# A change to a kernel

A Trainium2 kernel in raw Bass. Each change is traced through the code before it is run; then its result is given, and at the end why.

## The inputs

From the reference program:

~~~python
kernel_name = 'mk_macaron_d1_jaxref_r8_4761d8'
_drawn_inputs = setup_inputs
def setup_inputs(seed: int=0):
    np.random.seed(seed)
    _w = jnp.asarray
    def _L0_attn_setup():
        import jax, jax.numpy as jnp
        import numpy as np
        B, S, D = (2, 256, 256)
        H = 16
        HD = D // H
        key = jax.random.key(seed)
        ks = jax.random.split(key, 6)
        s = 1.0 / np.sqrt(D)
        return {'inputs': jax.random.normal(ks[0], (B, S, D), dtype=jnp.float32), 'w_q': jax.random.normal(ks[1], (D, D), dtype=jnp.float32) * s, 'w_k': jax.random.normal(ks[2], (D, D), dtype=jnp.float32) * s, 'w_v': jax.random.normal(ks[3], (D, D), dtype=jnp.float32) * s, 'w_o': jax.random.normal(ks[4], (D, D), dtype=jnp.float32) * s, 'b_o': jax.random.normal(ks[5], (D,), dtype=jnp.float32) * 0.02}
    _L0_attn_in = _L0_attn_setup()
    def _L0_ffn_setup():
        import jax, jax.numpy as jnp
        import numpy as np
        NUM_EXPERTS = 8
        TOP_K = 2
        key = jax.random.key(seed)
        ks = jax.random.split(key, 5)
        B, L, D, H = (2, 256, 256, 512)
        return {'layer_input': jax.random.normal(ks[0], (B, L, D), jnp.float32), 'router_weight': jax.random.normal(ks[1], (NUM_EXPERTS, D), jnp.float32) * 0.02, 'w_in': jax.random.normal(ks[2], (NUM_EXPERTS, 2 * H, D), jnp.float32) * 0.02, 'w_out': jax.random.normal(ks[3], (NUM_EXPERTS, D, H), jnp.float32) * 0.02, 'bias': jax.random.normal(ks[4], (D,), jnp.float32) * 0.02}
    _L0_ffn_in = _L0_ffn_setup()
    _d = {'L0_attn_inputs': _L0_attn_in['inputs'], 'L0_attn_w_q': _L0_attn_in['w_q'], 'L0_attn_w_k': _L0_attn_in['w_k'], 'L0_attn_w_v': _L0_attn_in['w_v'], 'L0_attn_w_o': _L0_attn_in['w_o'], 'L0_attn_b_o': _L0_attn_in['b_o'], 'L0_ffn_router_weight': _L0_ffn_in['router_weight'], 'L0_ffn_w_in': _L0_ffn_in['w_in'], 'L0_ffn_w_out': _L0_ffn_in['w_out'], 'L0_ffn_bias': _L0_ffn_in['bias']}
    _x0 = _d['L0_attn_inputs']
    _d['L0_attn_inputs'] = jax.random.normal(jax.random.fold_in(jax.random.key(seed), 1), (4, 256, 256), dtype=_x0.dtype)
    del _x0
    return _d
def setup_inputs(seed=0):
    import zlib
    import numpy as np
    out = dict(_drawn_inputs(seed))
    spreads = {}
    factors = {'L0_attn_b_o': 2.732,
     'L0_ffn_router_weight': 3.912,
     'L0_ffn_w_in': 3.387,
     'L0_ffn_w_out': 3.394}
    for name, (base, spread) in spreads.items():
        noise = np.random.default_rng([zlib.crc32(name.encode()), seed]).standard_normal(out[name].shape)
        drawn = base * np.exp(spread * noise) if base else spread * noise
        out[name] = jnp.asarray(drawn.astype(out[name].dtype))
    for name, factor in factors.items():
        out[name] = (out[name] * factor).astype(out[name].dtype)
    return out
~~~

## The kernel

This version passes the check below. Parts that the changes do not touch are left out, as marked.

~~~python
from contextlib import ExitStack
import numpy as np
import concourse.bass as bass
from concourse import mybir
ALU = mybir.AluOpType
ACT = mybir.ActivationFunctionType
F32 = mybir.dt.float32
F16 = mybir.dt.float16
BF16 = mybir.dt.bfloat16
I32 = mybir.dt.int32
U32 = mybir.dt.uint32
F32R = mybir.dt.float32r
AX_X = mybir.AxisListType.X
P = 128
BATCH, SEQ, D = 4, 256, 256
T = BATCH * SEQ
TILES = T // P
DK = D // P
# ... lines 19 to 21 left out
HPC = P // HD
# ... lines 23 to 27 left out
LAST = 2
SCATTERED = BLOCKS - LAST
S_EVEN, S_ODD = (SCATTERED + 1) // 2, SCATTERED // 2
ACC_BANK = (7, 5, 3, 2)
PE_ROWS = (((1, 1), (2, 1), (3, 1), (3, 0)), ((1, 1), (2, 1), (3, 1)))
DVE_ROWS = tuple(tuple((i, k) for i in range(T // P // 2) for k in range(TOPK) if (i, k) not in rows) for rows in PE_ROWS)
PAIRS = TOPK * TILES
NEG = -1.0e30
AHEAD = 4
FULL = TOPK * T // P
PEELED = 7
LOOPED = (BLOCKS - 2 - PEELED) // 2
AFTER = PEELED + 2 * LOOPED
EARLY = 3
CONSTS = 24
IDENT_CONSTS = 3
KSLOTS = 2
P_SCALE = 2.0 ** 15
VBANK = (3, 5, 6, 5, 6, 5, 6, 5)
VALUES = {1: (0, 2), 2: (2, 4), 3: (4, 6), 4: (6, 8)}
THIRDS = {2: (0, 2), 3: (2, 4), 4: (4, 6), 5: (6, 8)}
VSLOTS = 4
# ... lines 50 to 56 stand in the diff
WARM_START, WARM_RANKS, WARM_PLAN, WARM_TURNED = 12, ((6, 5), (6, 5)), (10, 8), (4, 4)
WARM_END = 5
WARM_TURN = (5, 3)
WARM_LN = (5, 2, 1, 0)
WARM_LAST = (4, 4)
WARM_FINISH = (3, 2, 1)
TPAIRS = TILES // 2
EPS = 1e-5
def build(nc, x_in, wq_in, wk_in, wv_in, wo_in, bo_in, wr_in, win_in, wout_in, bias_in, out):
    with ExitStack() as ctx:
        def sb(name, shape, dt=F32):
            return ctx.enter_context(nc.sbuf_tensor(name, shape, dt))
        def sem(name):
            return ctx.enter_context(nc.semaphore(name))
        bank = [ctx.enter_context(nc.psum_tensor(f"bank{i}", [P, 512], F32)) for i in range(8)]
        gate_dram = nc.dram_tensor("gate_scratch", (TOPK * T, 1), F32, kind="Internal").ap()
        xn_dram = nc.dram_tensor("xn_scratch", (T, D), F32, kind="Internal").ap()
        y_dram = nc.dram_tensor("y_scratch", (TOPK * T + BLOCKS * P, D), F32, kind="Internal").ap()
        w_hi = sb("w_hi", [P, E, DK, 2 * H], F32R)
        with ExitStack() as room:
            w_raw = room.enter_context(nc.sbuf_tensor("w_raw", [P, E, DK, 2 * H], F32))
        w_lo = sb("w_lo", [P, E, DK, 2 * H], F32R)
        with ExitStack() as room:
            slot_hot = [room.enter_context(nc.sbuf_tensor(f"slot_hot{k}", [P, TILES, P], F32R)) for k in range(LAST)]
        with ExitStack() as room:
# ... lines 82 to 88 left out
            with ExitStack() as inner_room:
                k_head = [inner_room.enter_context(nc.sbuf_tensor(f"k_head{u}", [P, 2, 2, SEQ], F32R)) for u in range(KSLOTS)]
            xnT_late = room_sb("xnT_late", [P, DK, T])
            wq, wk, wv, wo = [room_sb(name, [P, DK, D]) for name in ("wq", "wk", "wv", "wo")]
        w_out = sb("w_out", [P, E, HK, D])
        ctxT = wv
        xT_hi = [sb(f"xT_hi{u}", [P, DK, P], F32R) for u in range(2)]
        xT_lo = [sb(f"xT_lo{u}", [P, DK, P], F32R) for u in range(2)]
        q_hi, q_lo = xT_hi, xT_lo
        with ExitStack() as room:
# ... lines 99 to 103 left out
            k_hi = room_sb("k_hi", [P, DK, SEQ], F32R)
            k_lo = room_sb("k_lo", [P, DK, SEQ], F32R)
        with ExitStack() as room:
            room_sb("block_place", [P, 2 * 2 * D + 2 * H])
            gT_hi = room_sb("gT_hi", [P, HK, P], F32R)
            gT_lo = room_sb("gT_lo", [P, HK, P], F32R)
            wo_hi = [room_sb(f"wo_hi{u}", [P, HK, D], F32R) for u in range(2)]
            wo_lo = room_sb("wo_lo", [P, HK, D], F32R)
            gated_last = [room_sb(f"gated_last{part}", [P, D], F32R) for part in range(2)]
        with ExitStack() as room:
            gated_before = [room_sb("gated_before0", [P, D], F32R), room_sb("y_place", [P, D]),
                            room_sb("gated_before1", [P, D], F32R)]
        gated_rows = [gated_before[0::2], gated_last]
        arena = sb("arena", [P, 2 * 2 * D + 2 * H + 2 * HK * P + 3 * HK * D + 2 * D])
# ... lines 118 to 127 left out
        xn, at = view(arena, 0, [TILES, D])
        xn_late = view(arena, at, [TILES, D])[0]
        xnT, at = view(arena, at, [DK, T])
# ... lines 131 to 135 left out
        for i in range(2):
            xb[i], at = view(arena, at, [D])
            y[i], at = view(arena, at, [D])
# ... lines 139 to 141 left out
        assert LAST + y_experts <= SCATTERED - FULL + 1 and LAST * TILES * P <= (SCATTERED - LAST * 2 - FULL + 1) * HK * D
        y_in = view(w_out_words, LAST * HK * D, [TILES, TOPK, D])[0]
        wr = sb("wr", [P, DK, E])
        bias_row = sb("bias_row", [P, D])
        bo = sb("bo", [P, D])
        ident = sb("ident", [P, P])
        ident_b = sb("ident_b", [P, P], BF16)
        neg_mask = sb("neg_mask", [P, P], BF16)
        before = sb("before", [P, P], F16)
# ... lines 151 to 161 left out
        x = sb("x", [P, TILES, D])
# ... lines 163 to 198 left out
        neg_max = [sb(f"neg_max{u}", [P, 2, 2]) for u in range(2)]
        row_sum = placed[:, :, :, :].rearrange("p k i e -> p (k i e)")\
            .rearrange("p (b q h) -> p b q h", b=BATCH, q=2)
# ... lines 202 to 271 left out
        k_lo_ready = sem("k_lo_ready")
        q_ready = sem("q_ready")
# ... lines 274 to 277 left out
        head_max_done = sem("head_max_done")
        head_probs_ready = sem("head_probs_ready")
        tail_probs_ready = sem("tail_probs_ready")
        high_ready = sem("high_ready")
        low_ready = sem("low_ready")
        pT_ready = [sem(f"pT_ready{u}") for u in range(2)]
        pv_done = sem("pv_done")
        inv_ready = sem("inv_ready")
        ctx_summed = sem("ctx_summed")
        ctx_ready = sem("ctx_ready")
        ctxT_done = sem("ctxT_done")
        ctxT_ready = sem("ctxT_ready")
        o_done = sem("o_done")
        attn_added = sem("attn_added")
        stats_done = sem("stats_done")
        block = ctx.enter_context(nc.Block())
        def logits_bank(t):
            return bank[LBANK[[t in tiles for tiles in GROUPS].index(True)]]
        def after_first(f, j, n):
            return f or not isinstance(j, int) or j >= n
        def y_bank(j):
            return 1 if isinstance(j, int) and j == BLOCKS - 1 else 6
# ... lines 300 to 305 stand in the diff
            step(0, False, True)
            for b in range(1, BATCH):
                step(b, True, True)
            step(BATCH, True, False)
        def steps_of(new):
            return range(HPAIRS if new else SLAG + 4)
        def bc(ap, axis, shape):
            return ap.unsqueeze(axis).to_broadcast(shape)
        x_rows = x_in.rearrange("b (j p) d -> p (b j) d", p=P)
        out_rows = out.rearrange("b (j p) d -> p (b j) d", p=P)
        xn_rows = xn_dram.rearrange("(p i) d -> p i d", p=P)
        gate_rows = gate_dram.rearrange("(p i k) o -> p i (k o)", p=P, k=TOPK)
        y_rows = y_dram[0:TOPK * T, :].rearrange("(p i k) d -> p i k d", p=P, k=TOPK)
        @block.sync
        def _(sp):
            for i in range(TPAIRS):
                rows = slice(2 * i, 2 * i + 2)
                sp.dma_start(x[:, rows, :], x_rows[:, rows, :]).then_inc(x_loaded[i], 16)
            sp.dma_start(wr[:, :, :], wr_in.rearrange("(k p) e -> p k e", p=P)).then_inc(router_loaded, 16)
            def load_w_out(e):
                sp.dma_start(w_out[:, e, :, :], wout_in[e].rearrange("(k p) n -> p k n", p=P)).then_inc(wout_loaded[e], 16)
            def pass_on_w_out():
# ... lines 328 to 347 left out
            def turn_parts(g):
                u = g % 2
                sp.wait_ge(low_ready, g * 2 + 2)
                if g > 1:
                    sp.wait_ge(pv_done, g * 2 - 2)
                sp.dma_start(pT[u][:, :, :], parts_of(g)[:, :, :, :].rearrange("p a t k -> p (a t k)"), transpose=True)\
                    .then_inc(pT_ready[u], 16)
            for f in range(2):
                if f:
                    for g in range(BATCH * HPAIRS):
# ... lines 358 to 373 left out
                if f == 0:
                    sp.wait_ge(wo_lo_ready, BLOCKS)
                    for dst, src in ((wq, wq_in), (wk, wk_in), (wv, wv_in), (wo, wo_in)):
# ... lines 377 to 382 left out
        def _(pool):
# ... lines 384 to 398 left out
            then(pool.memset(ident[:, :], 0.0))
            select(ident[:, :], [[-1, P]], 0, 1, ALU.not_equal, 1.0)
# ... lines 401 to 422 left out
            then(pool.tensor_copy(ident_b[:, :], ident[:, :]))
# ... lines 424 to 427 left out
            def add_bias(phase, b, first=0, pairs=TPAIRS):
                pool.wait_ge(xn_ready, TILES * phase + 2 * (first + pairs))
                rows = x[:, 2 * first:2 * (first + pairs), :]
                pool.tensor_tensor(rows, rows, bc(b[:, :], 1, [P, 2 * pairs, D]), ALU.add).then_inc(bias_added, pairs)
# ... lines 432 to 491 left out
            def mask_keys(b, s):
# ... lines 493 to 496 left out
                reach(pool, head_scored, g + (1 - KSLOTS))
                for part, (k, ready) in enumerate(((k_hi, k_hi_ready), (k_lo, k_lo_ready))):
                    pool.wait_ge(ready, chunks)
                    for hh in range(2):
                        h = 2 * p + hh
                        ins = pool.tensor_tensor(k_head[s % KSLOTS][:, part, hh, :], k[:, c, :].bitcast(F32),
                                                 head_mask[:, h % HPC:h % HPC + 1].to_broadcast([P, SEQ]), ALU.mult)
                ins.then_inc(k_head_ready, 1)
            def step(b, old, new):
                for s in steps_of(new):
                    if old if s < SLAG else new:
                        mask_keys(b, s)
                    if not old and s == BIAS_STEP:
# ... lines 510 to 515 left out
        def _(act):
            def turn_out(phase, pairs=range(TPAIRS)):
                to = xnT_late if phase == 2 else xnT
                for pair in pairs:
                    act.wait_ge(xnT_in_psum, 4 * phase + pair + 1)
                    act.activation(to[:, :, pair * 256:(pair + 1) * 256],
                                   bank[pair % 2][:, :].rearrange("p (k t) -> p k t", k=DK), ACT.Copy)\
                        .then_inc(xnT_ready, 1)
            def scale_rows(f):
                for i, k in PE_ROWS[f]:
                    act.wait_ge(y_loaded[i], 16 * (f + 1))
                    for t in (2 * i, 2 * i + 1):
                        ins = act.activation(y_in[:, t, k, :], y_in[:, t, k, :], ACT.Copy, scale=gate[:, t, k:k + 1])
                    ins.then_inc(y_scaled, 1)
            def split_high(e, half):
                act.wait_ge(win_loaded[e], 16)
                act.activation(w_hi[:, e, half, :], w_raw[:, e, half, :], ACT.Copy).then_inc(w_hi_ready, 1)
            def copy_xT(f, j, u):
# ... lines 534 to 536 left out
                act.activation(xT_hi[u][:, :, :], bank[5][:, 0:D].rearrange("p (k t) -> p k t", k=DK), ACT.Copy)\
# ... lines 538 to 543 left out
            def copy_gT(f, j):
# ... lines 545 to 547 left out
                act.activation(gT_hi[:, :, :], bank[4][:, :].rearrange("p (c t) -> p c t", c=HK), ACT.Copy)\
                    .then_inc(gT_hi_ready, 1)
            def split_out(f, j, u):
# ... lines 551 to 557 left out
                act.activation(wo_hi[u][:, :, :], w_out[:, bass.ds(e, 1), :, :].rearrange("p o c d -> p (o c) d"), ACT.Copy)\
                    .then_inc(wo_hi_ready, 1)
            def copy_y(f, j, u, scatters_before):
# ... lines 561 to 565 left out
                act.activation(y[u][:, :], bank[6][:, 0:D], ACT.Copy).then_inc(y_copied, 1)
            def gate_y(f, j):
# ... lines 568 to 570 left out
                act.activation(gated_rows[k][0][:, :], bank[y_bank(j)][:, 0:D], ACT.Copy, scale=slot_gate[:, k:k + 1])\
                    .then_inc(gated_hi_ready, 1)
            def ffn(f):
                if f == 0:
                    turn_out(0, range(TPAIRS - 1))
                if f:
                    for n, t in enumerate(GROUPS[2]):
                        act.wait_ge(xnT_in_psum, 4 * 2 + TPAIRS + n)
                        act.activation(xnT_late[:, :, t * P:(t + 1) * P],
                                       bank[1 - n][:, 0:D].rearrange("p (k t) -> p k t", k=DK), ACT.Copy).then_inc(xnT_ready, 1)
# ... lines 581 to 613 left out
                    if splits:
                        split_high(j + EARLY, 1)
                    if isinstance(j, int) and j >= SCATTERED:
                        gate_y(f, j)
                    else:
                        copy_y(f, j, u, of_parity + base[u])
                for j in range(PEELED):
                    body(j, j % 2, j // 2)
                with act.Fori(0, LOOPED) as i:
                    for u in range(2):
                        body(i * 2 + (PEELED + u), (PEELED + u) % 2, i + (PEELED + u) // 2)
                for j in range(AFTER, BLOCKS):
                    body(j, j % 2, j // 2, j + 1 < BLOCKS, j + 2 < BLOCKS)
            ffn(0)
            scale_rows(0)
            act.activation(e1[:, :], gap[:, :], ACT.Exp)
            turn_out(1, (0,))
            act.wait_ge(x_added, TILES)
            def key_chunk(b, c):
                act.wait_ge(k_done, b * DK + (c + 1))
                reach(act, k_head_ready, b * HPAIRS + (CPAIRS * (c + 1) - HPAIRS))
                act.activation(k_hi[:, c, :], bank[7][:, 0:SEQ], ACT.Copy).then_inc(k_hi_ready, 1)
# ... lines 636 to 642 stand in the diff
                p, u = (s - SLAG) % HPAIRS, s % 2
                batch = b if s >= SLAG else b - 1
                if tail:
# ... lines 646 to 652 stand in the diff
                act.wait_ge(head_max_done, g + 1)
                for hh in range(2):
                    h = 2 * p + hh
                    keys = bank[2 + u][:, P * hh:P * (hh + 1)]
                    act.activation(keys, keys, ACT.Exp, bias=neg_max[u][:, 0, hh:hh + 1],
                                   accum_out=row_sum[:, bass.ds(batch, 1), 0, h:h + 1]).then_inc(head_probs_ready, 1)
            def high(b, s):
                g = b * HPAIRS + (s - SLAG - 1)
                u = (s - 1) % 2
                if g == 4:
                    act.wait_ge(v_ready, TILES)
                elif g > 1:
# ... lines 665 to 671 stand in the diff
                               scale=P_SCALE).then_inc(high_ready, 1)
            def step(b, old, new):
                for s in steps_of(new):
                    if old if s < SLAG + 1 else new:
                        high(b, s)
                    if old if s < SLAG else new:
                        exps(b, s, True)
                    if not old and s == 0:
                        turn_out(1, (1,))
                    if not old and s == 0:
                        key_chunk(0, 0)
                    if new and s == KEY_STEP[0] and b + 1 < BATCH:
                        key_chunk(b + 1, 0)
                    if new and s == KEY_STEP[1]:
                        key_chunk(b, 1)
                    if new and s in QUERY_STEP:
                        query_chunk(b, QUERY_STEP.index(s))
                    if old if s < SLAG else new:
# ... lines 690 to 696 stand in the diff
                    if s in VALUES and not old:
                        first, last = VALUES[s]
                        for t in range(first, last + 1):
                            if t < last:
                                act.wait_ge(v_done, t + 1)
                                act.activation(v[:, t, :, 0:HD],
                                               bank[VBANK[t]][:, 0:D].rearrange("p (h d) -> p h d", h=HEADS),
                                               ACT.Copy).then_inc(v_first_ready, 1)
                            if s == 1 and t == first:
                                turn_out(1, (3,))
                            if t > first:
                                act.wait_ge(v_rest_ready, t)
                                act.activation(v[:, t - 1, :, HD:2 * HD], v_rest[(t - 1) % VSLOTS][:, :, :], ACT.Copy)\
                                    .then_inc(v_second_ready, 1)
            def finish():
                turn_out(2, (0, 1))
                for qt in range(2):
                    act.wait_ge(ctxT_done, BATCH + qt)
                    act.activation(ctxT[:, :, qt * P:(qt + 1) * P], bank[OBANK[qt]][:, 0:D].rearrange("p (k t) -> p k t", k=DK),
                                   ACT.Copy, scale=1.0 / P_SCALE).then_inc(ctxT_ready, 1)
                turn_out(2, (2,))
            sweep(act, step)
# ... lines 719 to 722 left out
        def _(dve):
# ... lines 724 to 730 left out
            def measure(phase, i):
# ... lines 732 to 738 left out
                dve.tensor_scalar(var_eps[:, two], mv[:, two, 1], EPS, None, ALU.add).then_inc(var_ready, 1)
            def scale(phase, i):
                to = xn_late if phase == 2 else xn
                dve.wait_ge(rstd_ready, TPAIRS * phase + i + 1)
                for t in (2 * i, 2 * i + 1):
                    dve.tensor_scalar(to[:, t, :], x[:, t, :], mv[:, t, 0:1], rstd[:, t:t + 1], ALU.subtract, ALU.mult)\
# ... lines 745 to 772 left out
            def route(f):
# ... lines 774 to 776 left out
                dve.tensor_tensor(chosen[:, :, :], choice[:, 0, :, :], choice[:, 1, :, :], ALU.add).then_inc(chosen_ready, 1)
# ... lines 778 to 786 left out
                rank_at = mark(dve.tensor_reduce(rank[:, :].rearrange("p (k i) -> p k i", k=TOPK), placed[:, :, :, :],
                                                 AX_X, ALU.add))
                dve.wait_ge(route_step, over_at)
                blocks_at = mark(dve.tensor_reduce(n_blocks[:, :], over_edge[:, :, :], AX_X, ALU.add))
# ... lines 791 to 799 left out
                first_at = mark(dve.tensor_reduce(first_block[:, :], over_edge[:, :, :], AX_X, ALU.add))
                def in_twos(a):
                    return a.rearrange("p (n b) -> p n b", b=2)
                def one_hot(to, q, values, numbers):
                    shape = [P, q.stop - q.start, to.shape[2] // 2, 2]
                    return dve.tensor_tensor(to[:, q, :].rearrange("p q (n b) -> p q n b", b=2),
# ... lines 806 to 813 left out
                end_at = mark(dve.tensor_tensor(end_block[:, :], first_block[:, :], n_blocks[:, :], ALU.add))
                dve.wait_ge(route_step, placed_at)
                block_at = mark(dve.tensor_reduce(block_of[:, :].rearrange("p (k i) -> p k i", k=TOPK), placed[:, :, :, :],
                                                  AX_X, ALU.add))
# ... lines 818 to 820 left out
                block_at = mark(dve.tensor_tensor(block_twice[:, :, :], bc(block_of[:, :], 2, twice), bc(blk_i[:, :], 2, twice),
                                                  ALU.add))
# ... lines 823 to 831 left out
                then(dve.tensor_reduce(block_expert_f[:, :], past[:, :, :], AX_X, ALU.add))
# ... lines 833 to 839 left out
                dve.scalar_tensor_tensor(scatter_row[:, :], pair_of, 1.0, empty[:, :], ALU.subtract, ALU.add)\
                    .then_inc(scatter_ready, 1)
            def weigh_slots(f):
                dve.wait_ge(e1_ready, f + 1)
                then(dve.tensor_scalar(den[:, :], e1[:, :], 1.0, None, ALU.add))
# ... lines 845 to 851 left out
            def copy_xT_low(f, j, u):
# ... lines 853 to 855 left out
                dve.tensor_tensor(xT_lo[u][:, :, :], bank[5][:, 0:D].rearrange("p (k t) -> p k t", k=DK),
# ... lines 857 to 875 left out
            def add_half_bias(f, i):
# ... lines 877 to 879 left out
                dve.scalar_tensor_tensor(two, bc(bias_row[:, :], 1, [P, 2, D]), 0.5, two, ALU.mult, ALU.add)\
                    .then_inc(bias_added, 1)
            def gate_y_low(f, j):
                k = j - SCATTERED
                dve.wait_ge(gated_hi_ready, f * LAST + k + 1)
                dve.scalar_tensor_tensor(gated_rows[k][1][:, :], bank[y_bank(j)][:, 0:D], slot_gate[:, k:k + 1],
                                         gated_rows[k][0][:, :].bitcast(F32), ALU.mult, ALU.subtract).then_inc(gated_lo_ready, 1)
            def add_rows(f, i, k):
# ... lines 888 to 891 left out
                for t in (2 * i, 2 * i + 1):
                    ins = dve.scalar_tensor_tensor(x[:, t, :], y_in[:, t, k, :], gate[:, t, k:k + 1], x[:, t, :],
                                                   ALU.mult, ALU.add)
                ins.then_inc(rows_added, 1)
            def settle(f, i):
# ... lines 897 to 901 left out
                dve.tensor_tensor(two, two, bank[ACC_BANK[i]][:, :], ALU.add).then_inc(x_added, 2)
            def settle_all(f):
                settle(f, 0)
                for i in range(TPAIRS):
# ... lines 906 to 914 left out
                    if f == 0:
# ... lines 916 to 922 left out
                        dve.tensor_scalar(var_eps[:, two], mv[:, two, 1], EPS, None, ALU.add).then_inc(var_ready, 1)
# ... lines 924 to 951 left out
                        for i in range(1, TPAIRS):
                            add_half_bias(f, i)
                for j in range(PEELED):
                    body(j, j % 2)
                with dve.Fori(0, LOOPED) as i:
                    for u in range(2):
                        body(i * 2 + (PEELED + u), (PEELED + u) % 2)
                for j in range(AFTER, BLOCKS):
                    body(j, j % 2, j + 1 < BLOCKS, j + 2 < BLOCKS)
                gate_y_low(f, SCATTERED)
                dve.wait_ge(bias_added, TPAIRS * (2 * f + 1))
                add_rows(f, 0, 0)
                gate_y_low(f, SCATTERED + 1)
                add_rows(f, 0, 1)
                add_rows(f, 1, 0)
                settle_all(f)
            normalise(0)
            ffn(0)
            scale(1, TPAIRS - 1)
            def key_chunk(b, c):
                dve.wait_ge(k_hi_ready, b * DK + (c + 1))
# ... lines 973 to 979 stand in the diff
            def maxima(b, s, tail):
                g = b * HPAIRS + (s - SLAG)
                u = s % 2
# ... lines 983 to 989 stand in the diff
                    dve.tensor_reduce(neg_max[u][:, 0, :], bank[2 + u][:, 0:2 * P].rearrange("p (h k) -> p h k", h=2),
                                      AX_X, ALU.max, negate=True).then_inc(head_max_done, 1)
            def low(b, s, tail):
# ... lines 993 to 999 stand in the diff
            def invert(b):
                sums = row_sum[:, b - 1, :, :]
                dve.wait_ge(high_ready, b * HEADS)
                reach(dve, ctx_ready, b - 1)
                dve.reciprocal(inv_sum[:, :, :], sums).then_inc(inv_ready, 1)
            def add_up(b, qt):
                dve.wait_ge(pv_done, b * HEADS)
                dve.tensor_reduce(ctxv[:, qt, :, :], bank[5 + qt][:, :].rearrange("p (h w d) -> p h d w", w=2, d=HD),
                                  AX_X, ALU.add).then_inc(ctx_summed, 1)
            def divide(b):
                dve.wait_ge(inv_ready, b)
                dve.wait_ge(ctx_summed, b * 2)
                for qt in range(2):
                    ins = dve.tensor_tensor(ctxv[:, qt, :, :], ctxv[:, qt, :, :], bc(inv_sum[:, qt, :], 2, [P, HEADS, HD]), ALU.mult)
                ins.then_inc(ctx_ready, 1)
# ... lines 1015 to 1021 stand in the diff
                for t in (2 * b, 2 * b + 1):
                    ins = dve.bn_stats(stats[:, t, :], x[:, t, :])
                ins.then_inc(stats_done, 1)
            def sum_up(first, pairs):
                dve.wait_ge(stats_done, first + pairs)
                tiles = slice(2 * first, 2 * (first + pairs))
                for t in range(2 * first, 2 * (first + pairs)):
                    ins = dve.bn_aggr(mv[:, t, :], stats[:, t, :])
                then(ins)
                dve.tensor_scalar(var_eps[:, tiles], mv[:, tiles, 1], EPS, None, ALU.add).then_inc(var_ready, pairs)
            def step(b, old, new):
                for s in steps_of(new):
                    if old if s < SLAG else new:
                        maxima(b, s, True)
                    if old if s < SLAG + 1 else new:
                        low(b, s, True)
                    if old and new and s == SUM_STEP:
                        add_up(b, 0)
                    if old if s < SLAG else new:
                        maxima(b, s, False)
                    if not old and s == 0:
                        key_chunk(0, 0)
                    if new and s == KEY_STEP[0] and b + 1 < BATCH:
                        key_chunk(b + 1, 0)
                    if new and s == KEY_STEP[1]:
                        key_chunk(b, 1)
                    if new and s in QUERY_STEP:
                        query_chunk(b, QUERY_STEP.index(s))
                    if old if s < SLAG + 1 else new:
                        low(b, s, False)
                    if old and new and s == SUM_STEP - 1:
                        invert(b)
                    if old and new and s == SUM_STEP:
# ... lines 1055 to 1059 left out
                    if not new and s == 1:
                        measure_batch(2)
                        sum_up(0, BATCH - 1)
# ... lines 1063 to 1065 left out
                    if s in VALUES and not old:
                        for t in range(*VALUES[s]):
                            dve.wait_ge(v_first_ready, t + 1)
                            reach(dve, v_ready, t + 1 - VSLOTS)
                            dve.tensor_tensor(v_rest[t % VSLOTS][:, :, :],
                                              bank[VBANK[t]][:, 0:D].rearrange("p (h d) -> p h d", h=HEADS),
                                              v[:, t, :, 0:HD], ALU.subtract).then_inc(v_rest_ready, 1)
                    if s in THIRDS and not old:
# ... lines 1074 to 1077 left out
                    if s == OUT_STEP + 1:
                        if old:
# ... lines 1080 to 1083 left out
            def finish():
                dve.wait_ge(pv_done, BATCH * HEADS)
                for qt in range(2):
                    dve.tensor_reduce(ctxv[:, qt, :, :], bank[5 + qt][:, :].rearrange("p (h w d) -> p h d w", w=2, d=HD),
                                      AX_X, ALU.add).then_inc(ctx_summed, 1)
                    if qt == 0:
                        dve.reciprocal(inv_sum[:, :, :], row_sum[:, BATCH - 1, :, :]).then_inc(inv_ready, 1)
                        dve.wait_ge(inv_ready, BATCH)
                    dve.wait_ge(ctx_summed, 2 * (BATCH - 1) + qt + 1)
                    dve.tensor_tensor(ctxv[:, qt, :, :], ctxv[:, qt, :, :], bc(inv_sum[:, qt, :], 2, [P, HEADS, HD]), ALU.mult)\
                        .then_inc(ctx_ready, 1)
                scale(2, 2)
                for qt, t in enumerate(GROUPS[2]):
                    dve.wait_ge(o_done, BATCH + qt)
                    dve.tensor_tensor(x[:, t, :], x[:, t, :], bank[OBANK[qt]][:, 0:D], ALU.add).then_inc(attn_added, 1)
                    dve.wait_ge(attn_added, BATCH + 1 + qt)
# ... lines 1100 to 1109 left out
        def _(pe):
# ... lines 1111 to 1113 left out
            def turn(phase, pairs=range(TPAIRS)):
                source = xn_late if phase == 2 else xn
                for pair in pairs:
# ... lines 1117 to 1119 left out
                    for k in range(DK):
                        for i in range(2):
                            at = k * 256 + i * P
                            last = pe.transpose(bank[pair % 2][:, at:at + P], source[:, 2 * pair + i, k * P:(k + 1) * P],
                                                ident[:, :])
                    last.then_inc(xnT_in_psum, 1)
            def score_experts(f, pairs):
                source = xnT_late if f else xnT
                for pair in pairs:
                    pe.wait_ge(xnT_ready, 8 * f + pair + 1)
                    for i in (2 * pair, 2 * pair + 1):
                        for k in range(DK):
                            last = pe.matmul(logits_bank(i)[:, i * E:(i + 1) * E], source[:, k, i * P:(i + 1) * P], wr[:, k, :],
# ... lines 1133 to 1155 left out
            def turn_block(f, j, u, gathers):
# ... lines 1157 to 1159 left out
                for k in range(DK):
                    last = pe.transpose(bank[5][:, k * P:(k + 1) * P], xb[u][:, k * P:(k + 1) * P], ident[:, :])
# ... lines 1162 to 1183 left out
            def turn_gated(f, j, u):
# ... lines 1185 to 1187 left out
                for c in range(HK):
                    last = pe.transpose(bank[4][:, c * P:(c + 1) * P], g[:, c * P:(c + 1) * P], ident[:, :])
                last.then_inc(gT_in_psum, 1)
            def combine(f, j, u):
# ... lines 1192 to 1194 left out
                for part, (tok, wts, ready) in enumerate(((gT_hi, wo_hi[u], wo_hi_ready), (gT_hi, wo_lo, wo_lo_ready),
                                                          (gT_lo, wo_hi[u], gT_lo_ready))):
                    pe.wait_ge(ready, f * BLOCKS + j + 1)
                    for c in range(HK):
                        last = pe.matmul(bank[y_bank(j)][:, 0:D], tok[:, c, :], wts[:, c, :], start=(part == 0 and c == 0),
                                         stop=(part == 2 and c == HK - 1))
                last.then_inc(y_done, 1)
            def spread(f, j):
# ... lines 1203 to 1206 left out
                for i in range(TPAIRS):
                    for t in (2 * i, 2 * i + 1):
                        for part, rows in enumerate(gated_rows[k]):
                            last = pe.matmul(acc(t), slot_hot[k][:, t, :], rows[:, :], start=(k == 0 and part == 0 and t % 2 == 0),
# ... lines 1211 to 1213 left out
            def acc(t):
                return bank[ACC_BANK[t // 2]][:, t % 2 * D:(t % 2 + 1) * D]
            def add_scaled(f):
                for n, (i, k) in enumerate(PE_ROWS[f]):
                    pe.wait_ge(y_scaled, f * len(PE_ROWS[0]) + n + 1)
                    last_of = all(pair != i for pair, _ in PE_ROWS[f][n + 1:])
                    for t in (2 * i, 2 * i + 1):
                        last = pe.matmul(acc(t), ident[:, :], y_in[:, t, k, :], start=False, stop=(last_of and t % 2 == 1),
# ... lines 1222 to 1224 left out
            def ffn(f):
# ... lines 1226 to 1235 left out
                else:
                    for n, t in enumerate(GROUPS[2]):
                        pe.wait_ge(xn_ready, TILES * 2 + t + 1)
                        pe.wait_ge(xnT_ready, 4 * 2 + 2 + n)
                        for k in range(DK):
                            last = pe.transpose(bank[1 - n][:, k * P:(k + 1) * P], xn_late[:, t, k * P:(k + 1) * P], ident[:, :])
# ... lines 1242 to 1269 left out
                    if block_next:
                        project(f, j + 2, u, 0, e)
                    if gated_next:
                        turn_gated(f, j + 1, 1 - u)
                    if block_next:
                        project(f, j + 2, u, 1, e)
                for j in range(PEELED):
                    body(j, j % 2, j // 2)
                with pe.Fori(0, LOOPED) as i:
                    for u in range(2):
                        body(i * 2 + (PEELED + u), (PEELED + u) % 2, i + (PEELED + u) // 2)
                for j in range(AFTER, BLOCKS):
                    body(j, j % 2, j // 2, j + 1 < BLOCKS, j + 2 < BLOCKS)
                for j in range(SCATTERED, BLOCKS):
                    spread(f, j)
                add_scaled(f)
            pe.wait_ge(const_step, IDENT_CONSTS)
            warm(WARM_START)
            ffn(0)
            warm(WARM_TURN[0], 4)
            turn(1, (0,))
            warm(WARM_TURN[1], 4)
# ... lines 1292 to 1308 stand in the diff
                for t in range(first, last):
                    reach(pe, v_rest_ready, t - 1 if t >= 3 else 0)
                    for k in range(DK):
                        last = pe.matmul(bank[VBANK[t]][:, 0:D], xnT[:, k, t * P:(t + 1) * P], wv[:, k, :],
                                         start=(k == 0), stop=(k == DK - 1))
                    last.then_inc(v_done, 1)
            def scores(b, s, tail):
                g = b * HPAIRS + (s - SLAG)
                c, u = (s - SLAG) % HPAIRS // CPAIRS, s % 2
                keys = k_head[s % KSLOTS]
                mask = bc(neg_mask[:, :], 1, [P, 2, P])
                if tail:
# ... lines 1321 to 1328 stand in the diff
                width = SEQ if tail else P
                for n, (q, part) in enumerate(((q_hi[c], 0), (q_hi[c], 1), (q_lo[c], 0))):
                    pe.matmul(to, q[:, 1 if tail else 0, :], keys[:, part, :, 0:width], start=(n == 0), stop=False)
                pe.matmul(to[:, :, width - P:width], ident_b[:, :], mask, start=False, stop=True)\
                    .then_inc(tail_scored if tail else head_scored, 1)
            def weigh(b, s):
                g = b * HPAIRS + (s - SLAG - 4)
                ago = s < SLAG + 4
                turned = pT[g % 2]
                pe.wait_ge(pT_ready[g % 2], g // 2 * 16 + 16)
                for hh in range(2):
                    h = 2 * ((s - SLAG - 4) % HPAIRS) + hh
                    both, second = slice(2 * HD * h, 2 * HD * (h + 1)), slice(2 * HD * h + HD, 2 * HD * (h + 1))
                    for i, (qt, kt) in ((4 + hh, (0, 0)), (2 * hh, (1, 0)), (2 * hh + 1, (1, 1))):
                        rows = v[:, bass.ds(b * 2 + (kt - 2 * ago), 1), h, :]
                        to = bank[5 + qt]
                        pe.matmul(to[:, both], turned[:, i, :], rows[:, :, 0:2 * HD], start=(kt == 0), stop=False)
                        pe.matmul(to[:, second], turned[:, i, :], rows[:, :, 2 * HD:3 * HD], start=False, stop=False)
                        last = pe.matmul(to[:, both], turned[:, 6 + i, :], rows[:, :, 0:2 * HD], start=False, stop=(kt == qt))
# ... lines 1348 to 1371 stand in the diff
                        pe.wait_ge(attn_added, BATCH)
                        warm(WARM_END, 7)
                    if not new and s == SUM_STEP - 1:
                        turn(2, (0,))
                    if old if s < SLAG + 4 else new:
                        if s == SLAG + 4:
                            if old:
                                pe.wait_ge(ctx_summed, b * 2)
                            else:
                                pe.wait_ge(v_rest_ready, TILES)
                                pe.wait_ge(v_ready, 2)
                        weigh(b, s)
                    if not old and s == 0:
                        key_chunk(0, 0)
                    if new and s == KEY_STEP[0] and b + 1 < BATCH:
                        key_chunk(b + 1, 0)
                    if new and s == KEY_STEP[1]:
                        key_chunk(b, 1)
# ... lines 1390 to 1400 stand in the diff
                        turn(1, (1, 2))
                        pe.wait_ge(xnT_ready, TPAIRS + 2)
                    if not old and s == 1:
                        values(0, 1)
                        turn(1, (3,))
                        values(1, 2)
                        pe.wait_ge(xnT_ready, 2 * TPAIRS)
                    elif s in VALUES and not old:
                        values(*VALUES[s])
                if not old:
                    pe.wait_ge(v_ready, TILES)
            def turn_half(qt):
                pe.wait_ge(ctx_ready, BATCH + qt)
                for c in range(DK):
                    heads = ctxv[:, qt, c * HPC:(c + 1) * HPC, :].rearrange("p h d -> p (h d)")
                    last = pe.transpose(bank[OBANK[qt]][:, c * P:(c + 1) * P], heads, ident[:, :])
                last.then_inc(ctxT_done, 1)
            def project_half(qt):
                pe.wait_ge(ctxT_ready, BATCH + qt)
                for c in range(DK):
                    last = pe.matmul(bank[OBANK[qt]][:, 0:D], ctxT[:, c, qt * P:(qt + 1) * P], wo[:, c, :],
                                     start=(c == 0), stop=(c == DK - 1))
                last.then_inc(o_done, 1)
            def finish():
                turn(2, (1,))
                score_experts(1, (0,))
                turn_half(0)
# ... lines 1428 to 1433 left out
                pe.wait_ge(attn_added, BATCH + 1)
# ... lines 1435 to 1439 left out
def kernel(**inputs):
# ... lines 1441 to 1459 left out
    out = nc.dram_tensor("out", (BATCH, SEQ, D), F32, kind="ExternalOutput").ap()
    build(nc, *ins, out)
    return run_bass_kernel_spmd(nc, [{f"in_{n}": a for n, a in arrays.items()}], core_ids=[0]).results[0]["out"]
~~~

## The check

Each version is built for the chip and then run in the instruction-level simulator with its race detector on. The run must end, and the outputs must be finite and agree with the reference within bounds. A version can fail by a data race, a semaphore race, a deadlock, NaN or inf, wrong values, a read of memory that it has not written, or a refusal by the build. The simulator fills memory that was never written with NaN and refuses most reads of bytes that still belong to an earlier tile.

## Change 1, to the kernel above

~~~diff
--- before.py
+++ after.py
@@ -50,7 +50,7 @@
 GROUPS = (range(0, TILES // 2), range(TILES // 2, TILES - 2), range(TILES - 2, TILES))
 LBANK = (3, 7, 2)
 OBANK = (7, 4)
-KEY_STEP, QUERY_STEP = (6, 3), (0, 4)
+KEY_STEP, QUERY_STEP = (5, 3), (0, 4)
 SUM_STEP, OUT_STEP = 5, 6
 POOL_LEAD = 1
 BIAS_STEP = 4
@@ -300,6 +300,8 @@
         def reach(eng, signal, count):
             if not isinstance(count, int) or count > 0:
                 eng.wait_ge(signal, count)
+        def tail_bank(g):
+            return bank[(0, 1, 4)[g if g < 2 else (g - 2) % 3]]
         def parts_of(g):
             return parts[g if g < 2 else (g - 2) % 3]
         def sweep(eng, step):
@@ -636,7 +638,7 @@
             def query_chunk(b, c):
                 act.wait_ge(q_done, b * DK + (c + 1))
                 reach(act, head_scored, b * HPAIRS + (CPAIRS * (c + 1) - HPAIRS))
-                act.activation(q_hi[c][:, :, :], bank[4][:, 0:SEQ].rearrange("p (q t) -> p q t", q=2), ACT.Copy,
+                act.activation(q_hi[c][:, :, :], bank[7][:, 0:SEQ].rearrange("p (q t) -> p q t", q=2), ACT.Copy,
                                scale=1.0 / SEQ ** 0.5).then_inc(q_hi_ready, 1)
             def exps(b, s, tail):
                 g = b * HPAIRS + (s - SLAG)
@@ -646,7 +648,7 @@
                     act.wait_ge(tail_max_done, g + 1)
                     for hh in range(2):
                         h = 2 * p + hh
-                        keys = bank[u][:, hh * SEQ:(hh + 1) * SEQ]
+                        keys = tail_bank(g)[:, hh * SEQ:(hh + 1) * SEQ]
                         act.activation(keys, keys, ACT.Exp, bias=neg_max[u][:, 1, hh:hh + 1],
                                        accum_out=row_sum[:, bass.ds(batch, 1), 1, h:h + 1]).then_inc(tail_probs_ready, 1)
                     return
@@ -665,7 +667,7 @@
                     user = g - 2 if g < 4 else g - 3
                     act.wait_ge(pT_ready[user % 2], user // 2 * 16 + 16)
                 act.wait_ge(tail_probs_ready, g * 2 + 2)
-                act.activation(parts_of(g)[:, 0, 0:4, :], bank[u][:, :].rearrange("p (t k) -> p t k", t=4), ACT.Copy,
+                act.activation(parts_of(g)[:, 0, 0:4, :], tail_bank(g)[:, :].rearrange("p (t k) -> p t k", t=4), ACT.Copy,
                                scale=P_SCALE).then_inc(high_ready, 1)
                 act.wait_ge(head_probs_ready, g * 2 + 2)
                 act.activation(parts_of(g)[:, 0, 4:6, :], bank[2 + u][:, 0:2 * P].rearrange("p (t k) -> p t k", t=2), ACT.Copy,
@@ -690,7 +692,7 @@
                         exps(b, s, False)
                     if old and s == OUT_STEP:
                         act.wait_ge(ctxT_done, b)
-                        act.activation(ctxT[:, :, :], bank[4][:, :].rearrange("p (k t) -> p k t", k=DK), ACT.Copy,
+                        act.activation(ctxT[:, :, :], bank[7][:, :].rearrange("p (k t) -> p k t", k=DK), ACT.Copy,
                                        scale=1.0 / P_SCALE).then_inc(ctxT_ready, 1)
                     if not old and s == 0:
                         turn_out(1, (2,))
@@ -973,7 +975,7 @@
                 dve.tensor_tensor(k_lo[:, c, :], bank[7][:, 0:SEQ], k_hi[:, c, :].bitcast(F32), ALU.subtract)\
                     .then_inc(k_lo_ready, 1)
             def query_chunk(b, c):
-                scaled = bank[4][:, 0:SEQ].rearrange("p (q t) -> p q t", q=2)
+                scaled = bank[7][:, 0:SEQ].rearrange("p (q t) -> p q t", q=2)
                 dve.wait_ge(q_hi_ready, b * DK + (c + 1))
                 dve.scalar_tensor_tensor(q_lo[c][:, :, :], scaled, 1.0 / SEQ ** 0.5, q_hi[c][:, :, :].bitcast(F32),
                                          ALU.mult, ALU.subtract).then_inc(q_ready, 1)
@@ -983,7 +985,7 @@
                 if tail:
                     dve.wait_ge(tail_scored, g + 1)
                     reach(dve, tail_probs_ready, g * 2 - 2)
-                    dve.tensor_reduce(neg_max[u][:, 1, :], bank[u][:, :].rearrange("p (h k) -> p h k", h=2),
+                    dve.tensor_reduce(neg_max[u][:, 1, :], tail_bank(g)[:, :].rearrange("p (h k) -> p h k", h=2),
                                       AX_X, ALU.max, negate=True).then_inc(tail_max_done, 1)
                 else:
                     dve.wait_ge(head_scored, g + 1)
@@ -993,7 +995,7 @@
                 g = b * HPAIRS + (s - SLAG - 1)
                 u = (s - 1) % 2
                 tiles = slice(0, 4) if tail else slice(4, 6)
-                source = bank[u][:, :] if tail else bank[2 + u][:, 0:2 * P]
+                source = tail_bank(g)[:, :] if tail else bank[2 + u][:, 0:2 * P]
                 dve.wait_ge(high_ready, g * 2 + (1 if tail else 2))
                 dve.scalar_tensor_tensor(parts_of(g)[:, 1, tiles, :], source.rearrange("p (t k) -> p t k", k=P), P_SCALE,
                                          parts_of(g)[:, 0, tiles, :], ALU.mult, ALU.subtract).then_inc(low_ready, 1)
@@ -1015,7 +1017,7 @@
             def add_attention(b):
                 dve.wait_ge(o_done, b)
                 rows = x[:, bass.ds(b * 2 - 2, 2), :]
-                dve.tensor_tensor(rows, rows, bank[4][:, :].rearrange("p (q d) -> p q d", q=2), ALU.add)\
+                dve.tensor_tensor(rows, rows, bank[7][:, :].rearrange("p (q d) -> p q d", q=2), ALU.add)\
                     .then_inc(attn_added, 1)
             def measure_batch(b):
                 dve.wait_ge(attn_added, b + 2)
@@ -1292,17 +1294,17 @@
             pe.wait_ge(attn_w_loaded, 64)
             pe.wait_ge(xnT_ready, TPAIRS + 1)
             def key_chunk(b, c):
-                reach(pe, k_lo_ready, b * DK + c)
+                reach(pe, q_ready, b * DK + c)
                 for k in range(DK):
                     last = pe.matmul(bank[7][:, 0:SEQ], wk[:, k, c * P:(c + 1) * P], xnT[:, k, b * SEQ:(b + 1) * SEQ],
                                      start=(k == 0), stop=(k == DK - 1))
                 last.then_inc(k_done, 1)
             def query_chunk(b, c):
-                reach(pe, q_ready, b * DK + c)
+                pe.wait_ge(k_lo_ready, b * DK + (c + 1))
                 if c == 0:
                     reach(pe, attn_added, b)
                 for k in range(DK):
-                    last = pe.matmul(bank[4][:, 0:SEQ], wq[:, k, c * P:(c + 1) * P], xnT[:, k, b * SEQ:(b + 1) * SEQ],
+                    last = pe.matmul(bank[7][:, 0:SEQ], wq[:, k, c * P:(c + 1) * P], xnT[:, k, b * SEQ:(b + 1) * SEQ],
                                      start=(k == 0), stop=(k == DK - 1))
                 last.then_inc(q_done, 1)
             def values(first, last):
@@ -1321,8 +1323,9 @@
                     if (s - SLAG) % CPAIRS == 0:
                         pe.wait_ge(q_ready, b * DK + (c + 1 - (DK if s < SLAG else 0)))
                     pe.wait_ge(k_head_ready, g + 1)
-                    reach(pe, low_ready, g * 2 - 3)
-                    to = bank[u][:, :].rearrange("p (h k) -> p h k", h=2)
+                    if g != 4:
+                        reach(pe, low_ready, 2 * (g - 2 if g < 4 else g - 3) + 1)
+                    to = tail_bank(g)[:, :].rearrange("p (h k) -> p h k", h=2)
                 else:
                     reach(pe, low_ready, g * 2 - 2)
                     to = bank[2 + u][:, 0:2 * P].rearrange("p (h k) -> p h k", h=2)
@@ -1348,24 +1351,21 @@
                     last.then_inc(pv_done, 1)
             def turn_context(b, new):
                 pe.wait_ge(ctx_ready, b)
-                if new:
-                    pe.wait_ge(q_ready, b * DK + DK)
+                pe.wait_ge(k_lo_ready, min(b * DK + DK + 1, BATCH * DK))
                 for c in range(DK):
                     for qt in range(2):
                         heads = ctxv[:, qt, c * HPC:(c + 1) * HPC, :].rearrange("p h d -> p (h d)")
-                        last = pe.transpose(bank[4][:, c * SEQ + qt * P:c * SEQ + (qt + 1) * P], heads, ident[:, :])
+                        last = pe.transpose(bank[7][:, c * SEQ + qt * P:c * SEQ + (qt + 1) * P], heads, ident[:, :])
                 last.then_inc(ctxT_done, 1)
             def project_out(b, qt):
                 pe.wait_ge(ctxT_ready, b)
                 for c in range(DK):
-                    last = pe.matmul(bank[4][:, qt * D:(qt + 1) * D], ctxT[:, c, qt * P:(qt + 1) * P], wo[:, c, :],
+                    last = pe.matmul(bank[7][:, qt * D:(qt + 1) * D], ctxT[:, c, qt * P:(qt + 1) * P], wo[:, c, :],
                                      start=(c == 0), stop=(c == DK - 1))
                 if qt:
                     last.then_inc(o_done, 1)
             def step(b, old, new):
                 for s in steps_of(new):
-                    if old and new and s == OUT_STEP + 1:
-                        project_out(b, 0)
                     if old if s < SLAG else new:
                         scores(b, s, True)
                     if not new and s >= SLAG:
@@ -1390,11 +1390,13 @@
                     if new and s in QUERY_STEP:
                         query_chunk(b, QUERY_STEP.index(s))
                     if old and new and s == OUT_STEP + 1:
-                        project_out(b, 1)
+                        project_out(b, 0)
                     if not old and s == SLAG + 1:
                         pe.wait_ge(v_rest_ready, 1)
                     if old if s < SLAG else new:
                         scores(b, s, False)
+                    if old and new and s == OUT_STEP + 1:
+                        project_out(b, 1)
                     if old and new and s == OUT_STEP:
                         turn_context(b, new)
                     if not old and s == 0:
~~~

### Trace

1. The hunks in order.
   - Constants: `KEY_STEP` goes from (6, 3) to (5, 3).
   - `tail_bank(g)` is new: bank 0 for g=0, bank 1 for g=1, then 0, 1, 4 cyclically from g=2.
   - Act `query_chunk`: source bank 4 becomes bank 7.
   - Act `exps` tail and `high` tail: `bank[u]` becomes `tail_bank(g)`.
   - Act context copy: bank 4 becomes bank 7.
   - DVE `query_chunk` and `add_attention`: bank 4 becomes bank 7. DVE `maxima` and `low` tails use `tail_bank(g)`.
   - PE `key_chunk` waits on `q_ready` instead of `k_lo_ready`. PE `query_chunk` waits on `k_lo_ready`, `b * DK + (c + 1)`, and writes bank 7.
   - PE `scores` tail: the `low_ready` wait is recomputed for three banks, and g=4 has none.
   - PE `turn_context` and `project_out` use bank 7. The `q_ready` wait is replaced by `k_lo_ready`, `min(b*DK+DK+1, BATCH*DK)`.
   - PE `step`: the two `project_out` calls move later.

2. Sizes. D=256 and P=128 give DK=2. HD=16 gives 16 heads, HPAIRS=8 and CPAIRS=4. `SLAG` is on a left-out line. The wait for `v_rest_ready` 1 at `s == SLAG + 1` protects bank 3 (`VBANK[0]`) before a head score into `bank[2 + u]`, so SLAG+1 is odd. `add_up` at step 5 needs every old `weigh` (s < SLAG+4) done. SLAG=2 fits both.

3. Tail banks. Are writer and readers on one bank, and is reuse guarded? For g=2, 3, 4, 5, 6 the banks are 0, 1, 4, 0, 1. Act `exps`, Act `high`, DVE `maxima` and DVE `low` all use the same g per pair; `high` and `low` use s-SLAG-1 because they run a step later. Reuse at g=5 takes bank 0, last used by g=2. The wait is 2*(5-3)+1 = 5, and `low_ready` 5 is the tail `low` of g=2, as each g adds tail then head. At g=2 the previous user is g=0 and the wait is 1. At g=3 it is g=1 and the wait is 3. At g=4 bank 4 is first used in this phase and there is no wait; its last earlier user with readers is the gT transpose of `ffn(0)`, whose readers finish before the y sums that `x_added` follows. The new rotation holds.

4. `neg_max[u]` still has two slots. Could g overwrite g-2's maxima early? DVE `maxima` keeps `reach(dve, tail_probs_ready, g * 2 - 2)`, which is both halves of g-2 and earlier. That closes it.

5. Bank 7 in steady state, step b=1. PE order: query(1,0) at s=0, key(1,1) at s=3, query(1,1) at s=4, key(2,0) at s=5, `turn_context` at s=6, `project_out` at s=7.
   - query(1,0) waits for `k_lo_ready` 3, which is key(1,0).
   - key(1,1) waits for `q_ready` 3, which is query(1,0).
   - query(1,1) waits for `k_lo_ready` 4.
   - key(2,0) waits for `q_ready` 4.
   - `turn_context(1)` waits for `k_lo_ready` 5, which is key(2,0).
   - query(2,0) waits for `attn_added`, as before.
   Each writer waits for the last reader of the previous contents, and DVE reads after Act by `k_hi_ready` or `q_hi_ready`.

6. Last batch, b=3: there is no key(4,0), so `turn_context(3)` waits for `k_lo_ready` 8, which is key(3,1) at s=3. Does anything cover query(3,1) at s=4, now that the `q_ready` wait is gone? At s=6, `scores(3, 6, True)` runs first on PE with (s-SLAG)%4 = 0 and c=1, and `pe.wait_ge(q_ready, b * DK + (c + 1 ...))` is 8. That wait covers it.

7. Early key(b+1,0) at s=5. Act waits for `k_head_ready` 8(b+1)+4-8 = 8b+4, which is pair 3 of batch b. PE's tail score of pair 3 at s=5 already waits for the same count. No cycle arises there.

8. First trip, step(0, False, True), s=0. On PE, `scores` and `weigh` do not run (new, but s < SLAG). Then, in code order:
   - `if not old and s == 0: key_chunk(0, 0)`: `reach(pe, q_ready, 0)` gives no wait. It writes bank 7 and `k_done` becomes 1.
   - `if new and s in QUERY_STEP: query_chunk(b, ...)`: s=0 is `QUERY_STEP[0]`, so `pe.wait_ge(k_lo_ready, 0 * 2 + (0 + 1))`, that is 1.
   - only afterwards, `if not old and s == 0:` runs `turn(1, (1, 2))`.
   Before the change the middle item was `reach(pe, q_ready, 0)`, which emitted no wait.

9. Can `k_lo_ready` reach 1 while PE stands there? Its increment is in DVE `key_chunk(0,0)`, which first does `dve.wait_ge(k_hi_ready, 1)`. `k_hi_ready` comes from Act `key_chunk(0, 0)`. Act's step at s=0 reads `if not old and s == 0: turn_out(1, (1,))` and then `if not old and s == 0: key_chunk(0, 0)`. So Act must first finish `turn_out(1, (1,))`.

10. What does that wait for? `act.wait_ge(xnT_in_psum, 4 * phase + pair + 1)` with phase 1 and pair 1 is 6. `turn` increments `xnT_in_psum` once per pair. Phase 0 brings it to 4 and `turn(1, (0,))`, before the sweep, to 5. The sixth increment comes from pair 1 of `turn(1, (1, 2))`, which PE issues after `query_chunk(0, 0)`.

11. Is there another route? Phase-2 turns come later on PE (`turn(2, ...)` in the last step and `finish`). Act's queue is in order: the Trainium skill's TensorE page describes ScalarE as strict FIFO, and on PE only LDWEIGHTS is pulled ahead, not a matmul past a wait. The left-out lines inside `turn` can add waits but cannot move the call. The ring is closed: PE on `k_lo_ready` 1, DVE on `k_hi_ready` 1, Act on `xnT_in_psum` 6, and PE again.

12. Remaining place: `project_out(b, 0)` now sits after the s=7 tail score and waits for `ctxT_ready` b. Act supplies it at the end of its s=6 step from `ctxT_done` b, which PE issued at s=6. No cycle there.

13. Weighing: the rotation of tail banks and the steady-state sharing of bank 7 are ordered by their waits. The first query chunk, however, waits for a result that Act can deliver only after a transpose standing later in PE's own stream. The ring uses fixed program order and fixed counts, so every schedule meets it, at the very start of the attention sweep. The forecast is that the run stops in a deadlock there.

Verdict before the run: it deadlocks (chance of passing: 4 in 100).

### Result

The version deadlocked.

~~~text
DeadlockException: Deadlock detected!
simulate(): machine quiescent with 53 timeline(s) still parked — deadlock:
  core 0 I-1388: parked on SemWait { wait: SyncWait { sync_type: semaphore, id: 136, ant_name: Some("xnT_in_psum"), wait_mode: sem_ge_imm, wait_value: Some(6), wait_reg: None }, receive_overhead_ns: 8 }
  core 0 I-2818: parked on SemWait { wait: SyncWait { sync_type: semaphore, id: 190, ant_name: Some("k_hi_ready"), wait_mode: sem_ge_imm, wait_value: Some(1), wait_reg: None }, receive_overhead_ns: 7 }
[cut]
~~~

## Trying a fix

Steps 8 to 11 found it. I-1388 is Act's `turn_out(1, (1,))`, parked on `xnT_in_psum` 6; I-2818 is DVE's `key_chunk(0, 0)`, parked on `k_hi_ready` 1. Act must copy that first key chunk before it takes pair 1, leaving PE's wait on `k_lo_ready` intact.

~~~diff
--- before.py
+++ after.py
@@ -680,7 +680,7 @@
                         exps(b, s, True)
                     if not old and s == 0:
+                        key_chunk(0, 0)
+                    if not old and s == 0:
                         turn_out(1, (1,))
-                    if not old and s == 0:
-                        key_chunk(0, 0)
                     if new and s == KEY_STEP[0] and b + 1 < BATCH:
                         key_chunk(b + 1, 0)
~~~

Act's key copy then needs only `k_done` 1, which PE has already issued. DVE raises `k_lo_ready`, PE writes the query chunk and turns pair 1, and Act's `turn_out` and query copy follow. The key chunk reads only pair 0 of `xnT`. No wait or count changes. The remaining risk is a fault hidden behind the first: a left-out use of bank 4 or 7 in the sweep, or left-out waits inside `turn`. Chance of passing: 86 in 100.

The patched version passed the check.

The run confirms that the swap in ScalarE's first step clears the cycle and that no second fault shows in the simulator; the patched version was not run on a chip. The patch cures the fault: every wait stays, and bank 7 sharing and the early key chunk are kept. It gives up copying pair 1 of `xnT` ahead of the first key chunk. TensorE's step is another place: `turn(1, (1, 2))` could go before `query_chunk(0, 0)`. The waits inside `turn` are on left-out lines.

## Why change 1 failed

The rule comes from the code: a wait must not need an increment that, directly or through other engines, depends on an instruction standing later on the same in-order queue. The Trainium skill's TensorE page has matmuls in program order and ScalarE and VectorE strict FIFO, so a chip would hang too (not run).

Before the change, the first query chunk had no wait and wrote bank 4, which the key chunks did not use.

The trace in hindsight. The forecast was right. Steps 8 to 11 decided it, and they hold; the message prints two of the three waits of the ring.

Step 2 inferred SLAG=2, since the constant is on a left-out line; steps 6 and 7 use it, and step 8 needs only that it is above 0. Step 3's account of the earlier use of bank 4 leans on left-out lines, and step 11 on the unseen lines inside `turn`. None of these carries the finding. The patched version keeps the tail-bank rotation and all the bank 7 waits, and its pass supports steps 3, 5, 6, 7 and 12 for the simulator.

To carry over. When an instruction gets a new wait, because a buffer moved or for any other reason, run the first and last trips with their real counts and follow the increment back through each engine's program order, checking that no link stands behind the new wait on the same queue.
